# A change to a kernel

A Trainium2 kernel in raw Bass. Each change is traced through the code before it is run; then its result is given, and at the end why.

## The inputs

From the reference program:

~~~python
kernel_name = 'mk_conv_attn_hybrid_d2_conv_nchw512_r2_9337fd'
~~~

The reference program's inputs, by name, type and shape:

~~~text
x: float32 [4, 256, 32, 32]
L0_conv_gn_weight: float32 [256]
L0_conv_gn_bias: float32 [256]
L0_conv_qkv_w: float32 [768, 256]
L0_conv_qkv_b: float32 [768]
L0_conv_out_w: float32 [256, 256]
L0_conv_out_b: float32 [256]
L1_attn_qW1: float32 [256, 256]
L1_attn_qW2: float32 [256, 256]
L1_attn_kW1: float32 [256, 256]
L1_attn_kW2: float32 [256, 256]
L1_attn_vW1: float32 [256, 256]
L1_attn_vW2: float32 [256, 256]
L1_attn_aWq: float32 [256, 256]
L1_attn_aWk: float32 [256, 256]
L1_attn_aWv: float32 [256, 256]
L1_attn_Wout: float32 [256, 256]
L1_ffn_gate_w: float32 [256, 8]
L1_ffn_w1: float32 [8, 256, 1024]
L1_ffn_b1: float32 [8, 1024]
L1_ffn_w2: float32 [8, 1024, 256]
L1_ffn_b2: float32 [8, 256]
L1_ffn_ln_g: float32 [256]
L1_ffn_ln_b: float32 [256]
~~~

## The kernel

This version passes the check below. Parts that the changes do not touch are left out, as marked.

~~~python
from contextlib import ExitStack
import concourse.bass as bass
from concourse import mybir
P = 128
ALU = mybir.AluOpType
ACT = mybir.ActivationFunctionType
AXX = mybir.AxisListType.X
F32 = mybir.dt.float32
F32R = mybir.dt.float32r
I32 = mybir.dt.int32
PASSES = ((0, 0), (0, 1), (1, 0))
Q1, K1, V1, AQ, AK, SQ, VO, VA, QA, KA, VB = range(11)
DIRECT = 5
def at(turn, per_turn, n):
    return turn * per_turn + n
def hybrid_block_kernel(nc, x, q_w, k_w, v_w, oT, q_b, v_b, out_b, gn, W1, W2T, a_qk, a_vT, Wout,
                        gate_w, w1, b1, w2, b2, ln_g, ln_b, out):
    B, C, T = x.shape
    KC = C // P
    NT = T // P
    HALF = 512
    NH = T // HALF
    TOK = B * T
    TILES = TOK // P
    E = gate_w.shape[1]
    FF = w1.shape[2]
    FC = FF // P
    GROUP = C // 32
    STEP = 256
    SUB = STEP // P
    STEPS = TOK * 2 // STEP + E
    COLS = STEPS * SUB
# ... lines 33 to 38 left out
    xf_d = nc.dram_tensor("xf_rows", (TOK, C), F32, kind="Internal").ap()
# ... lines 40 to 43 left out
    ctx = ExitStack()
    with ctx:
        def psum(name, cols):
            return ctx.enter_context(nc.psum_tensor(name, [P, cols], F32))
        def sem(name):
            return ctx.enter_context(nc.semaphore(name))
        def sb(name, shape, dt=F32, scope=ctx):
            return scope.enter_context(nc.sbuf_tensor(name, shape, dt))
        ps = psum("ps", 8 * 512)
        def bank(n, cols=512, count=1):
            return ps[:, n * 512:(n - 1 + count) * 512 + cols]
        ident = sb("ident", [P, P])
        ones = sb("ones", [P, P])
        same_group = sb("same_group", [P, P])
# ... lines 58 to 63 stand in the diff
        wh = bs("wh", [P, VB + 1, KC, C], F32R)
        wl = bs("wl", [P, VB + 1, KC, C], F32R)
# ... lines 66 to 69 left out
        g_row = bs("g_row", [P, C])
        b_row = bs("b_row", [P, C])
        gate_sb = bs("gate_sb", [P, KC, E])
        xn = bs("xn", [P, KC, T])
        xs = [bs(f"xs{i}", [P, KC, T], F32R) for i in range(2)]
        qs = [bs(f"qs{i}", [P, KC, T], F32R) for i in range(2)]
        ks = [bs(f"ks{i}", [P, KC, T], F32R) for i in range(2)]
        tok = bs("tok", [P, NT, C])
        prob = bs("prob", [P, 2, T])
        pr = [bs(f"pr{i}", [P, 2, T], F32R) for i in range(2)]
# ... lines 80 to 97 left out
        tl_eps = bs("tl_eps", [P, 2, NT])
        tl_r = bs("tl_r", [P, 2, NT])
        tl_mr = bs("tl_mr", [P, 2, NT])
        tl_nb = bs("tl_nb", [P, 2, NT])
        xf = bs("xf", [P, NT, C])
        xfT = bs("xfT", [P, KC, T])
        spare = bs("spare", [P, 1])
        here = ExitStack()
        raw = sb("raw", [P, 14, KC * C], F32, here)
        raw_vo = sb("raw_vo", [P, KC * C], F32, here)
        vb_wide = sb("vb_wide", [P, KC, P], F32, here)
        vb_col = sb("vb_col", [P, KC], F32, here)
        here.close()
        us = [[sb(f"us{n}{i}", [P, KC, T], F32R, here) for i in range(2)] for n in range(2)]
        here.close()
        x2 = sb("x2", [P, NT, C], F32, here)
        r_out = sb("r_out", [P, NT, C], F32, here)
        between = sb("between", [P, NT, C], F32, here)
        tn = sb("tn", [P, NT, C], F32, here)
        here.close()
        hold_r1 = sb("hold_r1", [P, 8192], F32, batch_scope)
        vs = [sb(f"vs{i}", [P, NT, C], F32R, here) for i in range(2)]
        here.close()
        v32 = sb("v32", [P, NT, C], F32, here)
        vk = [sb(f"vk{i}", [P, 2, C], F32R, here) for i in range(2)]
        here.close()
        hold_r2 = sb("hold_r2", [P, 4096], F32, batch_scope)
        batch_scope.close()
        route_scope = ExitStack()
        def rs(name, shape, dt=F32):
            return sb(name, shape, dt, route_scope)
        expert_of = ctx.enter_context(nc.sbuf_tensor("expert_of", [P, STEPS], I32))
        fresh = ctx.enter_context(nc.sbuf_tensor("fresh", [P, STEPS], I32))
        gather_at = sb("gather_at", [P, COLS], I32)
        scatter_at = sb("scatter_at", [P, COLS], I32)
        slot_w = sb("slot_w", [P, COLS])
# ... lines 134 to 149 stand in the diff
        cnt_i = rs("cnt_i", [P, E], I32)
        cnt_s = rs("cnt_s", [P, E], I32)
        need = rs("need", [P, E])
        ends_t = [rs(f"ends{i}", [P, E]) for i in range(2)]
# ... lines 154 to 169 stand in the diff
        at_m = rs("at_m", [P, COLS])
        route_scope.close()
        ex_scope = ExitStack()
        def es(name, shape, dt=F32):
            return sb(name, shape, dt, ex_scope)
# ... lines 175 to 186 left out
        now_g = es("now_g", [P, 2, SUB], I32)
        now_s = es("now_s", [P, 2, SUB], I32)
# ... lines 189 to 193 left out
        def signal(name):
            S[name] = sem(name)
            return S[name]
# ... lines 197 to 243 left out
        tl_out = signal("tl_out")
        tl_own = signal("tl_own")
        x2_done = signal("x2_done")
        xf_norm = signal("xf_norm")
        r_ready = signal("r_ready")
        xf_ready = signal("xf_ready")
# ... lines 250 to 259 left out
        pool_end = signal("pool_end")
        sp_end = signal("sp_end")
# ... lines 262 to 267 stand in the diff
        tables = signal("tables")
        own_r = signal("own_r")
        w1_in = [signal(f"w1_in{n}") for n in range(2)]
# ... lines 271 to 290 left out
        r_in = [signal(f"r_in{n}") for n in range(2)]
        o_mm = signal("o_mm")
# ... lines 293 to 313 stand in the diff
        HI_AT = (3, 4, 6, 7, 8, 9)
        block = ctx.enter_context(nc.Block())
# ... lines 316 to 322 left out
        def _(sp):
# ... lines 324 to 334 left out
            with nc.allow_non_contiguous_dma(reason="rows read by every partition"):
                sp.dma_start(o_row[:, :], out_b.to_broadcast((P, C))).then_inc(wa_in, 16)
# ... lines 337 to 339 left out
            with nc.allow_non_contiguous_dma(reason="rows read by every partition"):
                sp.dma_start(g_row[:, :], ln_g.to_broadcast((P, C))).then_inc(wb_in, 16)
                sp.dma_start(b_row[:, :], ln_b.to_broadcast((P, C))).then_inc(wb_in, 16)
# ... lines 343 to 354 left out
            def rows_of(b):
# ... lines 356 to 358 left out
                sp.wait_ge(xf_ready, at(b, 2, 2))
                sp.sem_inc(sp_held, 1)
                sp.dma_start(xf_t[:, bass.ds(b * NT, NT), :], xf[:, :, :]).then_inc(xf_out, 16)
# ... lines 362 to 367 left out
            sp.wait_ge(tok_out, B * 16)
            sp.wait_ge(xf_out, B * 16)
# ... lines 370 to 372 left out
            def expert_load(s, n, u, first):
# ... lines 374 to 403 left out
                sp.dma_start(b2t[:, n, :], b2[bass.ds(e, 1), :].to_broadcast((P, C))).then_inc(b_in[n], 16)
# ... lines 405 to 427 left out
        def _(pool):
# ... lines 429 to 441 left out
            wide = same_group[:, :].rearrange("p (g c) -> p g c", c=GROUP)
            make(g.affine_select(out=wide, in_=wide, compare_op=ALU.is_ge, fill=0.0,
                                 base=0, pattern=[[-GROUP, P // GROUP], [0, GROUP]], channel_multiplier=1))
            pool.wait_ge(c_made, made[0])
            make(g.affine_select(out=wide, in_=wide, compare_op=ALU.is_ge, fill=0.0, base=GROUP - 1,
                                 pattern=[[GROUP, P // GROUP], [0, GROUP]], channel_multiplier=-1))
            assert made[0] == CONSTANTS
# ... lines 449 to 452 left out
                rsqrt(gn_r[:, :], gn_var[:, :]).then_inc(gn_pow_out, 1)
            def first_norm(b, i):
# ... lines 455 to 461 stand in the diff
                    ins.then_inc(tl_own, 1)
                    pool.wait_ge(tl_own, at(b, TL_OWN, n[0]))
                def scale(which, h):
                    c = slice(4 * h, 4 * h + 4)
                    pool.wait_ge(tl_in, at(b, 4, 2 * which + h + 1))
                    own_step(rsqrt(tl_r[:, which, c], tl_eps[:, which, c]))
                    own_step(g.tensor_tensor(tl_mr[:, which, c], tl_mv[:, which, c, 0], tl_r[:, which, c], ALU.mult))
                    g.tensor_tensor(tl_nb[:, which, c], tl_mr[:, which, c], minus_one[:, 0:4],
                                    ALU.mult).then_inc(tl_out, 1)
                def stream(h):
                    c = slice(4 * h, 4 * h + 4)
                    pool.wait_ge(x2_done, at(b, 2, h + 1))
                    g.tensor_tensor(r_out[:, c, :], tok[:, c, :], x2[:, c, :], ALU.add).then_inc(r_ready, 1)
                def affine(h):
                    c = slice(4 * h, 4 * h + 4)
                    pool.wait_ge(xf_norm, at(b, 2, h + 1))
                    own_step(g.tensor_tensor(xf[:, c, :], xf[:, c, :],
                                             g_row[:, :].unsqueeze(1).to_broadcast((P, 4, C)), ALU.mult))
                    g.tensor_tensor(xf[:, c, :], xf[:, c, :],
                                    b_row[:, :].unsqueeze(1).to_broadcast((P, 4, C)), ALU.add).then_inc(xf_ready, 1)
                scale(0, 0)
# ... lines 483 to 500 stand in the diff
            group_norm(0)
            image(0, True, False)
# ... lines 503 to 510 stand in the diff
            g.iota(number_i[:, :], pattern=[[P, TILES]], base=1, channel_multiplier=1).then_inc(num_done, 1)
            g.affine_select(out=before[:, :], in_=ones[:, :], compare_op=ALU.is_gt, fill=0.0,
                            base=0, pattern=[[1, P]], channel_multiplier=-1).then_inc(num_done, 1)
# ... lines 514 to 519 stand in the diff
                    pool.wait_ge(xt_mm, at(s, 1, -1))
# ... lines 521 to 528 left out
            def scatter(s, n, first):
# ... lines 530 to 535 left out
                for h in range(SUB):
                    g.indirect_dma_start(out=acc_d, out_offset=bass.IndirectOffsetOnAxis(
                        ap=now_s[:, n, h:h + 1], axis=0), in_=y_w[:, n, h, :], in_offset=None,
                        bounds_check=TOK - 1, oob_is_err=False, compute_op=ALU.add).then_inc(added, 16)
# ... lines 540 to 548 left out
            def split_w2(s, n, u):
# ... lines 550 to 552 left out
                for f in range(4, 8):
                    pool.wait_ge(ws_act, at(s, 8, f + 1))
                    c = slice((2 * (f - 4)) * C, (2 * (f - 4) + 2) * C)
                    g.tensor_tensor(w2s[n][1][:, :, :].rearrange("p f c -> p (f c)")[:, c], w2r[:, n, c],
                                    w2s[n][0][:, :, :].rearrange("p f c -> p (f c)")[:, c].bitcast(F32),
                                    ALU.subtract).then_inc(ws_pool, 1)
# ... lines 559 to 576 left out
        def _(act):
# ... lines 578 to 587 left out
            def norm_hi(b, k):
                act.wait_ge(xn_done, at(b, KC, k + 1))
                a.copy(xs[0][:, k, :], xn[:, k, :]).then_inc(xn_hi, 1)
            def tail_norm(b, which, h):
                src, dst, ready = ((tok, x2, x2_done), (x2, xf, xf_norm))[which]
                act.wait_ge(tl_out, at(b, 4, 2 * which + h + 1))
                for j in range(4 * h, 4 * h + 4):
                    ins = a.activation(dst[:, j, :], src[:, j, :], ACT.Identity,
                                       bias=tl_nb[:, which, j:j + 1], scale=tl_r[:, which, j:j + 1])
                ins.then_inc(ready, 1)
# ... lines 598 to 601 left out
            def image(b, first, last):
# ... lines 603 to 614 left out
                def exp1(i):
# ... lines 616 to 618 left out
                    a.activation(prob[:, i % 2, :], bank(2 * (i % 2), count=2), ACT.Exp,
# ... lines 620 to 629 left out
                if first:
# ... lines 631 to 638 stand in the diff
                if first:
# ... lines 640 to 656 stand in the diff
                for gi, (kind, o, n, m) in enumerate(R):
                    w(r_mm, RG, gi + 1)
                    src = bank(R_BANKS[gi % 4])
                    if kind == "u":
                        if n_u >= 2:
                            prior = [j for j in range(gi) if R[j][0] == "u"][-2]
# ... lines 663 to 665 left out
                    elif kind == "p":
# ... lines 667 to 669 left out
                    if gi == TN_AT - 1:
                        hi_tn(1)
                    if not first and gi in (GATE_AT, GATE_AT + 1):
                        gate_columns(b - 1, gi - GATE_AT)
                def exp2(i):
# ... lines 675 to 677 left out
                    a.activation(prob[:, i % 2, :], bank(2 * (i % 2), count=2), ACT.Exp,
# ... lines 679 to 683 left out
                    a.copy(pr[0][:, i % 2, :], prob[:, i % 2, :]).then_inc(p2_hi, 1)
# ... lines 685 to 692 stand in the diff
                norm_hi(0, k)
            image(0, True, False)
            with act.Fori(1, B - 1) as b:
                image(b, False, False)
            image(B - 1, False, True)
            act.wait_ge(xf_out, (B - 1) * 16)
            for which in range(2):
                for h in range(2):
                    tail_norm(B - 1, which, h)
            for h in range(2):
                gate_columns(B - 1, h)
            act.wait_ge(xf_col, 2 * B)
            act.sem_inc(act_end, 1)
            act.wait_ge(top_done, 2)
            a.activation(exps[:, :, :], scratch[:, :, :], ACT.Exp).then_inc(exp_done, 1)
            act.wait_ge(tables, 4)
            def w_piece(s, n, u, f):
                first = isinstance(s, int) and s < 2
                if f < 4:
# ... lines 712 to 724 left out
                c = slice((f % 4) * 512, (f % 4 + 1) * 512)
# ... lines 726 to 783 left out
        def route(dve, v):
            done = [0]
            def step(ins):
                done[0] += 1
# ... lines 788 to 821 stand in the diff
            step(v.tensor_copy(prefix[0][:, 1:TILES, :], tile_n[:, 0:TILES - 1, :]))
            src, d = 0, 1
            while d < TILES:
                settle()
                step(v.tensor_copy(prefix[1 - src][:, 0:d, :], prefix[src][:, 0:d, :]))
                step(v.tensor_tensor(prefix[1 - src][:, d:, :], prefix[src][:, d:, :],
                                     prefix[src][:, :TILES - d, :], ALU.add))
                src, d = 1 - src, 2 * d
            settle()
            step(v.tensor_tensor(cnt_f[:, :], prefix[src][:, TILES - 1, :], tile_n[:, TILES - 1, :], ALU.add))
            settle()
            step(v.tensor_scalar(cnt_i[:, :], cnt_f[:, :], float(STEP - 1), None, ALU.add))
            settle()
            shift = STEP.bit_length() - 1
            step(v.tensor_single_scalar(cnt_s[:, :], cnt_i[:, :], shift, ALU.logical_shift_right))
# ... lines 837 to 841 left out
            while d < E:
                settle()
                step(v.tensor_copy(ends_t[1 - es_][:, 0:d], ends_t[es_][:, 0:d]))
                step(v.tensor_tensor(ends_t[1 - es_][:, d:], ends_t[es_][:, d:], ends_t[es_][:, :E - d], ALU.add))
                es_, d = 1 - es_, 2 * d
            settle()
            step(v.tensor_tensor(base[:, :], ends_t[es_][:, :], need[:, :], ALU.subtract))
            settle()
            step(v.tensor_scalar(base[:, :], base[:, :], float(STEP), None, ALU.mult))
            step(v.tensor_tensor(past[:, :, :], iota[:, 0:STEPS].unsqueeze(2).to_broadcast((P, STEPS, E)),
                                 ends_t[es_][:, :].unsqueeze(1).to_broadcast((P, STEPS, E)), ALU.is_ge))
            settle()
            step(v.tensor_reduce(expert_f[:, :], past[:, :, :], AXX, ALU.add))
            settle()
            v.tensor_scalar(expert_of[:, :], expert_f[:, :], float(E - 1), None, ALU.min).then_inc(tables, 1)
# ... lines 857 to 859 left out
            rank = bank(0, TILES * E).rearrange("p (t e) -> p t e", e=E)
            step(v.tensor_tensor(slot_all[:, :, :], rank, prefix[src][:, :, :], ALU.add))
# ... lines 862 to 890 stand in the diff
            settle()
            step(v.tensor_scalar(gather_at[:, :], at_f[:, :], 0.0, None, ALU.max))
            step(v.tensor_scalar(at_m[:, :], at_f[:, :], 0.0, float(SKIP), ALU.is_lt, ALU.mult))
            settle()
            v.tensor_tensor(scatter_at[:, :], at_f[:, :], at_m[:, :], ALU.add).then_inc(tables, 1)
        @block.vector
        def _(dve):
# ... lines 898 to 900 left out
            def step(ins):
                count[0] += 1
                ins.then_inc(own, 1)
            def settle():
                dve.wait_ge(own, before_turn[0] + count[0])
# ... lines 906 to 910 left out
            def first_block_weights():
                dve.wait_ge(c_made, CONSTANTS)
                dve.wait_ge(wa_in, A_IN)
                for k in range(KC):
                    v.tensor_scalar(vb_wide[:, k, :], ones[:, :], vb_col[:, k:k + 1], None,
                                    ALU.mult).then_inc(vb_ready, 1)
            def folded_lo(n):
                dve.wait_ge(w_hi, HI_AT[n])
                v.tensor_tensor(flat_l[:, FOLDS[n], :], bank(FOLD_BANK[n]), flat_h[:, FOLDS[n], :].bitcast(F32),
                                ALU.subtract).then_inc(w_lo, 1)
            def group_stats(b, at_bank, part):
# ... lines 922 to 932 left out
                elif part == 1:
# ... lines 934 to 939 left out
                    v.tensor_tensor(gn_d2[:, :], gn_d[:, :], gn_d[:, :], ALU.mult).then_inc(gn_stat, 1)
                elif part == 2:
                    w(gn_mm, 2, 2)
                    v.scalar_tensor_tensor(gn_var[:, :], bank(at_bank)[:, 8:8 + KC], GN_EPS, gn_avg[:, :, 1],
                                           ALU.add, ALU.add).then_inc(gn_pow_in, 1)
# ... lines 945 to 952 left out
            def group_apply(b, k):
                v.tensor_scalar(xn[:, k, :], xn[:, k, :], gn_s[:, k:k + 1], gn_t[:, k:k + 1],
                                ALU.mult, ALU.add).then_inc(xn_done, 1)
            def group_lo(b, k):
                dve.wait_ge(xn_hi, at(b, KC, k + 1))
                v.tensor_tensor(xs[1][:, k, :], xn[:, k, :], xs[0][:, k, :].bitcast(F32),
                                ALU.subtract).then_inc(xn_lo, 1)
# ... lines 960 to 965 left out
            def tail_stats(b, which, h):
                if which:
                    dve.wait_ge(x2_done, at(b, 2, h + 1))
                else:
                    dve.wait_ge(added2, at(b, 1, 1))
                src = (tok, x2)[which]
                c = range(4 * h, 4 * h + 4)
                for i in c:
                    step(v.bn_stats(tl_bn[:, which, i, :], src[:, i, :]))
                settle_aggr()
                for i in c:
                    step(v.bn_aggr(tl_mv[:, which, i, :], tl_bn[:, which, i, :]))
                settle()
                v.tensor_scalar(tl_eps[:, which, 4 * h:4 * h + 4], tl_mv[:, which, 4 * h:4 * h + 4, 1], LN_EPS,
                                None, ALU.add).then_inc(tl_in, 1)
# ... lines 981 to 984 left out
            def image(b, first, last):
                def w(s, per, n):
                    dve.wait_ge(s, at(b, per, n))
                def project_lo(gi):
                    w(pj_hi, PJ, gi + 1)
                    if gi < 4:
                        n, m = gi // 2, gi % 2
                        c = slice(n * HALF, (n + 1) * HALF)
                        v.scalar_tensor_tensor(qs[1][:, m, c], bank(gi), s_bias[:, m:m + 1],
                                               qs[0][:, m, c].bitcast(F32),
                                               ALU.add, ALU.subtract).then_inc(pj_lo, 1)
                    else:
                        j = gi - 4
                        v.tensor_tensor(vs[1][:, 2 * j:2 * j + 2, :].rearrange("p j c -> p (j c)"),
                                        bank(gi),
                                        vs[0][:, 2 * j:2 * j + 2, :].rearrange("p j c -> p (j c)").bitcast(F32),
                                        ALU.subtract).then_inc(pj_lo, 1)
# ... lines 1002 to 1005 left out
                def lo1(i):
                    w(pt_hi, NT, i + 1)
                    v.tensor_tensor(pr[1][:, i % 2, :], bank(4, count=2), pr[0][:, i % 2, :].bitcast(F32),
                                    ALU.subtract).then_inc(pt_lo, 1)
                    step(v.reciprocal(row_inv[:, i:i + 1], row_sum[:, i:i + 1]))
                def out1(i):
# ... lines 1012 to 1016 left out
                    v.scalar_tensor_tensor(tok[:, i, :], bank(6 + i % 2)[:, 0:C], row_inv[:, i:i + 1],
                                           tok[:, i, :], ALU.mult, ALU.add).then_inc(t_done, 1)
# ... lines 1019 to 1023 left out
                    v.tensor_scalar(ln_eps[:, i:i + 1], ln_mv[:, i, 1:2], LN_EPS, None,
                                    ALU.add).then_inc(ln_in, 1)
                def norm1(i):
                    w(ln_out, NT, i + 1)
                    v.tensor_scalar(tn[:, i, :], tok[:, i, :], ln_mv[:, i, 0:1], ln_r[:, i:i + 1],
                                    ALU.subtract, ALU.mult).then_inc(tn_tok, 1)
                def lo_tn(h):
                    w(tn_hi, 2, h + 1)
                    c = slice(h * HALF, (h + 1) * HALF)
                    v.tensor_tensor(xs[1][:, :, c], bank(2 * h, count=2).rearrange("p (k t) -> p k t", k=KC),
                                    xs[0][:, :, c].bitcast(F32), ALU.subtract).then_inc(tn_lo, 1)
                project_lo(0)
                project_lo(1)
                if not first:
                    tail_add(b - 1)
# ... lines 1039 to 1053 stand in the diff
                                    flat_h[:, 0:DIRECT, :].bitcast(F32), ALU.subtract).then_inc(w_lo, 1)
                    for n in range(2, len(FOLDS)):
                        folded_lo(n)
                for i in range(NT):
                    lo1(i)
                    if i + 2 < NT:
                        max1(i + 2)
                    if i >= 1:
# ... lines 1062 to 1069 stand in the diff
                out1(NT - 1)
                norm1(NT - 1)
                if not first:
                    w(xf_ready, 2, 0)
                    w(tok_out, 16, 0)
                n_u = 0
                for gi, (kind, o, n, m) in enumerate(R):
                    if kind != "v":
                        w(r_act, RG, gi + 1)
                    c = slice(n * HALF, (n + 1) * HALF)
                    if kind == "u":
# ... lines 1081 to 1083 left out
                        v.tensor_tensor(dst[1][:, m, c], prob[:, n_u % 2, 0:HALF], dst[0][:, m, c].bitcast(F32),
                                        ALU.subtract).then_inc(r_dve, 1)
                        n_u += 1
                    elif kind == "p":
                        v.tensor_tensor((qs, ks)[o][1][:, m, c], bank(R_BANKS[gi % 4]),
                                        (qs, ks)[o][0][:, m, c].bitcast(F32), ALU.subtract).then_inc(r_dve, 1)
# ... lines 1090 to 1101 left out
                def lo2(i):
                    w(p2_hi, NT, i + 1)
                    v.tensor_tensor(pr[1][:, i % 2, :], prob[:, i % 2, :], pr[0][:, i % 2, :].bitcast(F32),
                                    ALU.subtract).then_inc(p2_lo, 1)
                def values2(i):
# ... lines 1107 to 1111 left out
                    step(v.tensor_scalar(vk[0][:, i % 2, :], v32[:, i, :], row_inv[:, i:i + 1], None, ALU.mult))
                    settle()
                    v.scalar_tensor_tensor(vk[1][:, i % 2, :], v32[:, i, :], row_inv[:, i:i + 1],
                                           vk[0][:, i % 2, :].bitcast(F32), ALU.mult,
                                           ALU.subtract).then_inc(v2_done, 1)
# ... lines 1117 to 1119 left out
                for i in range(NT):
                    values2(i)
                    lo2(i)
                    if i + 2 < NT:
                        max2(i + 2)
# ... lines 1125 to 1132 stand in the diff
            group_stats(0, 3, 2)
            group_stats(0, 3, 3)
# ... lines 1135 to 1141 left out
            v.tensor_tensor(o_row[:, :], bank(7, C), o_row[:, :], ALU.add).then_inc(w_lo, 1)
            for k in range(KC):
                group_lo(0, k)
# ... lines 1145 to 1147 left out
            with dve.Fori(1, B - 1) as b:
                before_turn[0] = at(b - 1, OWN_IMAGE, start)
                image(b, False, False)
# ... lines 1151 to 1161 stand in the diff
            route(dve, v)
            def w_piece(s, n, u, f):
# ... lines 1164 to 1169 left out
                c = slice(f * 512, (f + 1) * 512)
                v.tensor_tensor(w1s[n][1][:, :, :].rearrange("p k f -> p (k f)")[:, c], w1r[:, n, c],
                                w1s[n][0][:, :, :].rearrange("p k f -> p (k f)")[:, c].bitcast(F32),
                                ALU.subtract).then_inc(ws_dve, 1)
            def x_lo(s, n):
                dve.wait_ge(xt_hi, at(s, 1, 1))
                v.tensor_tensor(xt[n][1][:, :, :].rearrange("p k t -> p (k t)"), bank(6),
                                xt[n][0][:, :, :].rearrange("p k t -> p (k t)").bitcast(F32),
                                ALU.subtract).then_inc(xt_lo, 1)
# ... lines 1179 to 1202 left out
            def chunks(i, n, first, last, split):
                if True:
                    s = i * 2 + n
                    for f in range(FC):
# ... lines 1207 to 1212 left out
                        v.tensor_tensor(hs[1][:, f, :], h32[:, gi % 4, :], hs[0][:, f, :].bitcast(F32),
                                        ALU.subtract).then_inc(h_lo, 1)
# ... lines 1215 to 1233 left out
        def _(pe):
            t = nc.tensor
            def three(out, left, right, first=True, last=True, **more):
                for n, (l, r) in enumerate(PASSES):
                    ins = t.matmul(out, left[l], right[r], start=first and n == 0, stop=last and n == 2, **more)
# ... lines 1239 to 1249 left out
            def group_average(b, at_bank, part):
# ... lines 1251 to 1254 left out
                             start=True, stop=True).then_inc(gn_mm, 1)
                else:
# ... lines 1257 to 1264 stand in the diff
                                              xf[:, 4 * h + j, k * P:(k + 1) * P], ident[:, :])
                    ins.then_inc(xf_mm, 1)
            def gate(b):
                for j in range(NT):
                    if j % 4 == 0:
                        pe.wait_ge(xf_col, at(b, 2, j // 4 + 1))
                    for k in range(KC):
                        ins = t.matmul(bank(0)[:, j * E:(j + 1) * E], xfT[:, k, j * P:(j + 1) * P],
# ... lines 1273 to 1288 left out
            def image(b, first, last):
# ... lines 1290 to 1316 left out
                def turn_tn(h):
                    w(tn_tok, NT, 4 * h + 4)
                    for k in range(KC):
                        for j in range(4):
                            ins = t.transpose(bank(2 * h + k)[:, j * P:(j + 1) * P],
                                              tn[:, 4 * h + j, k * P:(k + 1) * P], ident[:, :])
                    ins.then_inc(tn_mm, 1)
# ... lines 1324 to 1347 left out
                    pe.wait_ge(w_lo, 7)
                for i in range(NT):
# ... lines 1350 to 1363 stand in the diff
                        turn_tn(1)
                    if not first and gi == GATE_AT:
                        gate_turn(b - 1)
                    if not first and gi == GATE_AT + 3:
                        gate(b - 1)
                    if not last and gi in PE_GN:
                        if not first:
                            pe.wait_ge(xf_col, at(b - 1, 2, 2))
                        group_average(b + 1, GN_BANK, PE_GN[gi])
                    if gi == 0:
                        w(tn_lo, 2, 1)
                    if gi == 2:
# ... lines 1376 to 1382 stand in the diff
                        if R[gi - 4][0] == "p":
                            w(r_dve, RD, R_DVE[gi - 4])
                    if kind != "u" and R[gi - 1][:2] != R[gi][:2]:
                        w(r_dve, RD, R_DVE[max(j for j in range(gi) if R[j][:2] == ("u", o))])
# ... lines 1387 to 1391 left out
                    if kind == "u":
# ... lines 1393 to 1395 left out
                    elif kind == "p":
# ... lines 1397 to 1454 left out
            with pe.Fori(1, B - 1) as b:
                image(b, False, False)
            image(B - 1, False, True)
            pe.wait_ge(p2_exp, B * NT)
            gate_turn(B - 1)
            gate(B - 1)
            pe.wait_ge(g_mm, B)
            pe.sem_inc(pe_end, 1)
            pe.wait_ge(top_done, 3)
            pe.wait_ge(num_done, 3)
            flat = either[:, :, :].rearrange("p t e -> p (t e)")
# ... lines 1466 to 1474 stand in the diff
                pe.wait_ge(g_in[n], at(u, SUB * 16, SUB * 16))
                if not (isinstance(s, int) and s == 0):
# ... lines 1477 to 1542 left out
def kernel(**inputs):
# ... lines 1544 to 1548 left out
    B, C, H, W = x.shape
# ... lines 1550 to 1552 left out
    E, F = a["L1_ffn_b1"].shape
# ... lines 1554 to 1578 left out
~~~

## The check

Each version is built for the chip and then run in the instruction-level simulator with its race detector on. The run must end, and the outputs must be finite and agree with the reference within bounds. A version can fail by a data race, a semaphore race, a deadlock, NaN or inf, wrong values, a read of memory that it has not written, or a refusal by the build. The simulator fills memory that was never written with NaN and refuses most reads of bytes that still belong to an earlier tile. The race detector takes semaphore waits and drains, with what follows from them, as order. Queue order serves between TensorE's matmuls and transposes, except in the row-tile case below; on another engine it does not order a compute instruction's write after an earlier compute instruction's read, whatever the distance. It also counts as data races, when nothing orders them, two engines on one PSUM bank and 32-partition quadrant, reads included; two matmuls from different row tiles of one tiling mode into one bank and quadrant; and two Pool instructions in which different Q7 cores both read or both write the same 16 partitions, the cores being counted from each operand's start partition. A wait on an engine's compute instruction covers its earlier compute instructions. Most reads of SBUF or PSUM bytes last written under another tensor's name are refused, padding included.

## Change 1, to the kernel above

~~~diff
--- before.py
+++ after.py
@@ -58,6 +58,8 @@
         minus_half = sb("minus_half", [P, 8])
         minus_one = sb("minus_one", [P, 8])
         logits = sb("logits", [P, TILES, E])
+        top8 = sb("top8", [P, TILES, 8])
+        top_i = sb("top_i", [P, TILES, 8], mybir.dt.uint32)
         batch_scope = ExitStack()
         def bs(name, shape, dt=F32):
             return sb(name, shape, dt, batch_scope)
@@ -134,16 +136,14 @@
         before = rs("before", [P, P])
         iota_i = rs("iota_i", [P, P], I32)
         iota = rs("iota", [P, P])
-        top8 = rs("top8", [P, TILES, 8])
-        top_i = rs("top_i", [P, TILES, 8], mybir.dt.uint32)
-        top_f = rs("top_f", [P, TILES, 8])
+        top_f = rs("top_f", [P, 2, TILES])
         exps = rs("exps", [P, TILES, E])
         zsum = rs("zsum", [P, TILES])
         zinv = rs("zinv", [P, TILES])
-        is_top = [rs(f"is_top{k}", [P, TILES, E]) for k in range(2)]
+        is_top = rs("is_top", [P, 2, TILES, E])
         either = rs("either", [P, TILES, E])
-        scratch = rs("scratch", [P, TILES, E])
-        top_w = [rs(f"top_w{k}", [P, TILES]) for k in range(2)]
+        scratch = rs("scratch", [P, 2, TILES, E])
+        top_w = rs("top_w", [P, 2, TILES])
         prefix = [rs(f"prefix{i}", [P, TILES, E]) for i in range(2)]
         slot_all = rs("slot_all", [P, TILES, E])
         cnt_f = rs("cnt_f", [P, E])
@@ -154,16 +154,19 @@
         base = rs("base", [P, E])
         past = rs("past", [P, STEPS, E])
         expert_f = rs("expert_f", [P, STEPS])
-        slot_f = [rs(f"slot_f{k}", [P, TILES]) for k in range(2)]
-        slot_i = [rs(f"slot_i{k}", [P, TILES], I32) for k in range(2)]
-        lo_i = [rs(f"lo_i{k}", [P, TILES], I32) for k in range(2)]
-        hi_i = [rs(f"hi_i{k}", [P, TILES], I32) for k in range(2)]
-        lo_f = [rs(f"lo_f{k}", [P, TILES]) for k in range(2)]
-        hi_f = [rs(f"hi_f{k}", [P, TILES]) for k in range(2)]
+        slot_f = rs("slot_f", [P, 2, TILES])
+        slot_i = rs("slot_i", [P, 2, TILES], I32)
+        lo_i = rs("lo_i", [P, 2, TILES], I32)
+        hi_i = rs("hi_i", [P, 2, TILES], I32)
+        lo_f = rs("lo_f", [P, 2, TILES])
+        hi_f = rs("hi_f", [P, 2, TILES])
         number_i = rs("number_i", [P, TILES], I32)
         number = rs("number", [P, TILES])
-        pick_lo = rs("pick_lo", [P, 4, P])
-        pick_hi = rs("pick_hi", [P, 4, 2, COLS])
+        PICK = 8
+        pick_lo = rs("pick_lo", [P, 2 * TILES, P])
+        pick_hi = rs("pick_hi", [P, 2 * TILES, 2, COLS])
+        one_hot = rs("one_hot", [P, 2, PICK, COLS])
+        route_spare = rs("route_spare", [P, 1])
         at_f = rs("at_f", [P, COLS])
         at_g = rs("at_g", [P, COLS])
         at_s = rs("at_s", [P, COLS])
@@ -262,6 +265,8 @@
         top_done = signal("top_done")
         exp_done = signal("exp_done")
         rank_mm = signal("rank_mm")
+        digits = signal("digits")
+        pick_lo_done = signal("pick_lo_done")
         pick_done = signal("pick_done")
         pick_mm = signal("pick_mm")
         num_done = signal("num_done")
@@ -293,21 +298,24 @@
         o_act = signal("o_act")
         o_dve = signal("o_dve")
         o_out = [signal(f"o_out{n}") for n in range(2)]
-        R = [("u", 0, 0, 0), ("u", 0, 0, 1), ("u", 1, 0, 0), ("u", 1, 0, 1),
-             ("u", 0, 1, 0), ("u", 0, 1, 1), ("u", 1, 1, 0), ("u", 1, 1, 1)]
-        R += [("p", 0, n, m) for n in range(NH) for m in range(KC)]
-        R += [("u", 2, n, m) for n in range(NH) for m in range(KC)]
-        R += [("p", 1, n, m) for n in range(NH) for m in range(KC)]
+        def parts(kind, operand, half):
+            return [(kind, operand, half, m) for m in range(KC)]
+        R = (parts("u", 0, 0) + parts("u", 1, 0) + parts("p", 0, 0) + parts("p", 1, 0)
+             + parts("u", 0, 1) + parts("u", 1, 1) + parts("u", 2, 0) + parts("p", 0, 1)
+             + parts("u", 2, 1) + parts("p", 1, 1))
         R += [("v", 2, j, 0) for j in range(NT // 2)]
         RG = len(R)
         R_DVE = [sum(k != "v" for k, *_ in R[:g + 1]) for g in range(RG)]
         RD = R_DVE[-1]
         R_BANKS = (4, 5, 6, 7)
-        TN_AT = 3
-        GATE_AT = 8
-        PE_GN = {12: 0, 16: 1}
-        DVE_GN = {8: 0, 14: 1, 18: 2, 19: 3}
+        TN_AT = 5
+        H1_AT = 8
+        GATE_AT = 10
+        PE_GN = {14: 0, 18: 1}
+        DVE_GN = {10: 0, 15: 1, 18: 2, 19: 3}
         GN_BANK = 1
+        ACT_TAIL = {0: (0, 1), 3: (1, 0), 4: (1, 1)}
+        DVE_TAIL = {2: (1, 0), 3: (1, 1)}
         FOLDS = (SQ, VO, VA, QA, KA, VB)
         FOLD_BANK = (4, 5, 4, 5, 6, 7)
         FOLD_AT = (1, 2, 5, 6, 7, 8)
@@ -455,7 +463,7 @@
                 pool.wait_ge(ln_in, at(b, NT, i + 1))
                 rsqrt(ln_r[:, i:i + 1], ln_eps[:, i:i + 1]).then_inc(ln_out, 1)
             TL_OWN = 8 + 2
-            def last_norms(b, between_norms):
+            def last_norms(b, between_norms, affines=True):
                 n = [0]
                 def own_step(ins):
                     n[0] += 1
@@ -483,18 +491,20 @@
                 stream(0)
                 scale(0, 1)
                 stream(1)
+                between_norms(0)
+                between_norms(1)
                 scale(1, 0)
-                between_norms(0)
+                between_norms(2)
                 scale(1, 1)
-                between_norms(1)
-                affine(0)
-                between_norms(2)
-                affine(1)
-                assert n[0] == TL_OWN
+                if affines:
+                    affine(0)
+                    between_norms(3)
+                    affine(1)
+                assert n[0] == TL_OWN or not affines
             def image(b, first, last):
                 if not first:
                     last_norms(b - 1, lambda i: first_norm(b, i))
-                for i in range(0 if first else 3, NT):
+                for i in range(0 if first else 4, NT):
                     first_norm(b, i)
                 if not last:
                     group_norm(b + 1)
@@ -503,8 +513,8 @@
             with pool.Fori(1, B - 1) as b:
                 image(b, False, False)
             image(B - 1, False, True)
-            last_norms(B - 1, lambda i: None)
-            pool.wait_ge(xf_ready, 2 * B)
+            last_norms(B - 1, lambda i: None, affines=False)
+            pool.wait_ge(tl_out, 4 * B)
             pool.sem_inc(pool_end, 1)
             ends(pool, 1, (pe_end, act_end, dve_end, sp_end))
             g.iota(iota_i[:, :], pattern=[[1, P]], base=0, channel_multiplier=0).then_inc(num_done, 1)
@@ -514,6 +524,13 @@
             pool.wait_ge(num_done, 3)
             g.tensor_copy(iota[:, :], iota_i[:, :]).then_inc(num_done, 1)
             g.tensor_copy(number[:, :], number_i[:, :]).then_inc(num_done, 1)
+            pool.wait_ge(digits, 1)
+            for c in range(2 * TILES // PICK):
+                k, first = c * PICK // TILES, c * PICK % TILES
+                g.tensor_tensor(pick_lo[:, c * PICK:(c + 1) * PICK, :],
+                                iota[:, :].unsqueeze(1).to_broadcast((P, PICK, P)),
+                                lo_f[:, k, first:first + PICK].unsqueeze(2).to_broadcast((P, PICK, P)),
+                                ALU.is_equal).then_inc(pick_lo_done, 1)
             pool.wait_ge(tables, 4)
             def gather(s, n, first):
                 if not first:
@@ -631,8 +648,6 @@
                     act.wait_ge(w_lo, 3)
                 for gi in range(6):
                     project_hi(gi)
-                if not first:
-                    tail_norm(b - 1, 0, 0)
                 exp1(0)
                 for gi in range(6, PJ):
                     project_hi(gi)
@@ -640,17 +655,17 @@
                     act.wait_ge(wb_in, B_IN)
                     a.copy(flat_h[:, 0:DIRECT, :], raw[:, 4:4 + DIRECT, :]).then_inc(w_hi, 1)
                 else:
-                    tail_norm(b - 1, 0, 1)
+                    tail_norm(b - 1, 0, 0)
                 exp1(1)
                 if first:
                     for n in range(2, len(FOLDS)):
                         folded_hi(n)
                 for i in range(NT):
                     hi1(i)
+                    if not first and i in ACT_TAIL:
+                        tail_norm(b - 1, *ACT_TAIL[i])
                     if i + 2 < NT:
                         exp1(i + 2)
-                    if not first and i < 2:
-                        tail_norm(b - 1, 1, i)
                     if i == 6:
                         hi_tn(0)
                 n_u = 0
@@ -685,8 +700,8 @@
                 for i in range(NT):
                     exp2(i)
                     hi2(i)
-                    if not last and i in (3, 4):
-                        norm_hi(b + 1, i - 3)
+                    if not last and i in (2, 3):
+                        norm_hi(b + 1, i - 2)
             folded_hi(0)
             folded_hi(1)
             for k in range(KC):
@@ -788,34 +803,30 @@
                 ins.then_inc(own_r, 1)
             def settle():
                 dve.wait_ge(own_r, done[0])
+            def pair(a):
+                return a[:, :, :].rearrange("p k t -> p (k t)")
             def wide(a):
                 return a.unsqueeze(2).to_broadcast((P, TILES, E))
-            for t in range(TILES):
-                step(v.max(top8[:, t, :], logits[:, t, :]))
-            settle()
-            v.tensor_tensor(scratch[:, :, :], logits[:, :, :], wide(top8[:, :, 0]), ALU.subtract).then_inc(top_done, 1)
-            for t in range(TILES):
-                step(v.max_index(top_i[:, t, :], top8[:, t, :], logits[:, t, :]))
-            settle()
-            v.tensor_copy(top_f[:, :, :], top_i[:, :, :]).then_inc(top_done, 1)
+            v.tensor_tensor(scratch[:, 0, :, :], logits[:, :, :], wide(top8[:, :, 0]),
+                            ALU.subtract).then_inc(top_done, 1)
+            v.tensor_copy(top_f[:, :, :], top_i[:, :, 0:2].rearrange("p t k -> p k t")).then_inc(top_done, 1)
             dve.wait_ge(top_done, 2)
             dve.wait_ge(num_done, 5)
-            experts = iota[:, 0:E].unsqueeze(1).to_broadcast((P, TILES, E))
-            for k in range(2):
-                step(v.tensor_tensor(is_top[k][:, :, :], wide(top_f[:, :, k]), experts, ALU.is_equal))
-            settle()
-            v.tensor_tensor(either[:, :, :], is_top[0][:, :, :], is_top[1][:, :, :], ALU.add).then_inc(top_done, 1)
+            step(v.tensor_tensor(is_top[:, :, :, :].rearrange("p k t e -> p (k t) e"),
+                                 pair(top_f).unsqueeze(2).to_broadcast((P, 2 * TILES, E)),
+                                 iota[:, 0:E].unsqueeze(1).to_broadcast((P, 2 * TILES, E)), ALU.is_equal))
+            settle()
+            v.tensor_tensor(either[:, :, :], is_top[:, 0, :, :], is_top[:, 1, :, :], ALU.add).then_inc(top_done, 1)
             dve.wait_ge(exp_done, 1)
             step(v.tensor_reduce(zsum[:, :], exps[:, :, :], AXX, ALU.add))
+            for k in range(2):
+                step(v.tensor_tensor(scratch[:, k, :, :], exps[:, :, :], is_top[:, k, :, :], ALU.mult))
             settle()
             step(v.reciprocal(zinv[:, :], zsum[:, :]))
+            step(v.tensor_reduce(pair(top_w), scratch[:, :, :, :].rearrange("p k t e -> p (k t) e"), AXX, ALU.add))
+            settle()
             for k in range(2):
-                settle()
-                step(v.tensor_tensor(scratch[:, :, :], exps[:, :, :], is_top[k][:, :, :], ALU.mult))
-                settle()
-                step(v.tensor_reduce(top_w[k][:, :], scratch[:, :, :], AXX, ALU.add))
-                settle()
-                step(v.tensor_tensor(top_w[k][:, :], top_w[k][:, :], zinv[:, :], ALU.mult))
+                step(v.tensor_tensor(top_w[:, k, :], top_w[:, k, :], zinv[:, :], ALU.mult))
             dve.wait_ge(rank_mm, 1)
             tile_n = bank(1, TILES * E).rearrange("p (t e) -> p t e", e=E)
             step(v.memset(prefix[0][:, 0:1, :], 0.0))
@@ -862,29 +873,31 @@
             settle()
             step(v.tensor_tensor(slot_all[:, :, :], slot_all[:, :, :],
                                  base[:, :].unsqueeze(1).to_broadcast((P, TILES, E)), ALU.add))
+            settle()
             for k in range(2):
+                step(v.tensor_tensor(scratch[:, k, :, :], slot_all[:, :, :], is_top[:, k, :, :], ALU.mult))
+            settle()
+            step(v.tensor_reduce(pair(slot_f), scratch[:, :, :, :].rearrange("p k t e -> p (k t) e"), AXX, ALU.add))
+            settle()
+            step(v.tensor_copy(pair(slot_i), pair(slot_f)))
+            settle()
+            step(v.tensor_single_scalar(pair(lo_i), pair(slot_i), P - 1, ALU.bitwise_and))
+            step(v.tensor_single_scalar(pair(hi_i), pair(slot_i), 7, ALU.logical_shift_right))
+            settle()
+            v.tensor_copy(pair(lo_f), pair(lo_i)).then_inc(digits, 1)
+            step(v.tensor_copy(pair(hi_f), pair(hi_i)))
+            settle()
+            for c in range(2 * TILES // PICK):
+                k, t = c * PICK // TILES, slice(c * PICK % TILES, c * PICK % TILES + PICK)
+                step(v.tensor_tensor(one_hot[:, c % 2, :, :], iota[:, 0:COLS].unsqueeze(1).to_broadcast((P, PICK, COLS)),
+                                     hi_f[:, k, t].unsqueeze(2).to_broadcast((P, PICK, COLS)), ALU.is_equal))
                 settle()
-                step(v.tensor_tensor(scratch[:, :, :], slot_all[:, :, :], is_top[k][:, :, :], ALU.mult))
+                step(v.tensor_tensor(pick_hi[:, c * PICK:(c + 1) * PICK, 0, :], one_hot[:, c % 2, :, :],
+                                     number[:, t].unsqueeze(2).to_broadcast((P, PICK, COLS)), ALU.mult))
+                step(v.tensor_tensor(pick_hi[:, c * PICK:(c + 1) * PICK, 1, :], one_hot[:, c % 2, :, :],
+                                     top_w[:, k, t].unsqueeze(2).to_broadcast((P, PICK, COLS)), ALU.mult))
                 settle()
-                step(v.tensor_reduce(slot_f[k][:, :], scratch[:, :, :], AXX, ALU.add))
-                settle()
-                step(v.tensor_copy(slot_i[k][:, :], slot_f[k][:, :]))
-                settle()
-                step(v.tensor_single_scalar(lo_i[k][:, :], slot_i[k][:, :], P - 1, ALU.bitwise_and))
-                step(v.tensor_single_scalar(hi_i[k][:, :], slot_i[k][:, :], 7, ALU.logical_shift_right))
-                settle()
-                step(v.tensor_copy(lo_f[k][:, :], lo_i[k][:, :]))
-                step(v.tensor_copy(hi_f[k][:, :], hi_i[k][:, :]))
-            settle()
-            for j in range(2 * TILES):
-                t, k = j // 2, j % 2
-                if j >= 4:
-                    dve.wait_ge(pick_mm, j - 3)
-                v.tensor_scalar(pick_lo[:, j % 4, :], iota[:, :], lo_f[k][:, t:t + 1], None, ALU.is_equal)
-                v.tensor_scalar(pick_hi[:, j % 4, 0, :], iota[:, 0:COLS], hi_f[k][:, t:t + 1],
-                                number[:, t:t + 1], ALU.is_equal, ALU.mult)
-                v.tensor_scalar(pick_hi[:, j % 4, 1, :], iota[:, 0:COLS], hi_f[k][:, t:t + 1],
-                                top_w[k][:, t:t + 1], ALU.is_equal, ALU.mult).then_inc(pick_done, 1)
+                v.memset(route_spare[:, :], 0.0).then_inc(pick_done, 1)
             dve.wait_ge(pick_mm, 2 * TILES)
             v.tensor_copy(slot_w[:, :], bank(2)[:, COLS:2 * COLS]).then_inc(tables, 1)
             step(v.tensor_scalar(at_f[:, :], bank(2)[:, 0:COLS], -1.0, None, ALU.add))
@@ -1039,15 +1052,15 @@
                 project_lo(2)
                 project_lo(3)
                 project_lo(4)
-                if not first:
-                    tail_stats(b - 1, 0, 0)
                 project_lo(5)
                 max1(0)
                 if not first:
-                    tail_stats(b - 1, 0, 1)
+                    tail_stats(b - 1, 0, 0)
                 project_lo(6)
                 project_lo(7)
                 max1(1)
+                if not first:
+                    tail_stats(b - 1, 0, 1)
                 if first:
                     dve.wait_ge(w_hi, 5)
                     v.tensor_tensor(flat_l[:, 0:DIRECT, :], raw[:, 4:4 + DIRECT, :],
@@ -1062,8 +1075,8 @@
                         out1(i - 1)
                     if i >= 2:
                         norm1(i - 2)
-                    if not first and i < 2:
-                        tail_stats(b - 1, 1, i)
+                    if not first and i in DVE_TAIL:
+                        tail_stats(b - 1, *DVE_TAIL[i])
                     if i == 6:
                         lo_tn(0)
                 norm1(NT - 2)
@@ -1125,8 +1138,8 @@
                     if not last:
                         if i in (1, 2):
                             group_apply(b + 1, i - 1)
-                        if i in (4, 5):
-                            group_lo(b + 1, i - 4)
+                        if i in (3, 4):
+                            group_lo(b + 1, i - 3)
             group_stats(0, 3, 0)
             first_block_weights()
             group_stats(0, 3, 1)
@@ -1151,11 +1164,32 @@
                 assert count[0] == OWN_IMAGE, count[0]
             before_turn[0], count[0] = start + (B - 2) * OWN_IMAGE, 0
             image(B - 1, False, True)
+            settle()
+            def tops(tiles):
+                for t in tiles:
+                    step(v.max(top8[:, t, :], logits[:, t, :]))
+                settle()
+                for t in tiles:
+                    step(v.max_index(top_i[:, t, :], top8[:, t, :], logits[:, t, :]))
             tail_add(B - 1)
-            for which in range(2):
-                for h in range(2):
-                    tail_stats(B - 1, which, h)
+            tail_stats(B - 1, 0, 0)
+            tail_stats(B - 1, 0, 1)
+            tail_stats(B - 1, 1, 0)
+            tops(range(0, NT))
+            tail_stats(B - 1, 1, 1)
+            tops(range(NT, 2 * NT))
+            for h in range(2):
+                c = slice(4 * h, 4 * h + 4)
+                dve.wait_ge(xf_norm, 2 * (B - 1) + h + 1)
+                step(v.tensor_tensor(xf[:, c, :], xf[:, c, :],
+                                     g_row[:, :].unsqueeze(1).to_broadcast((P, 4, C)), ALU.mult))
+                settle()
+                v.tensor_tensor(xf[:, c, :], xf[:, c, :],
+                                b_row[:, :].unsqueeze(1).to_broadcast((P, 4, C)), ALU.add).then_inc(xf_ready, 1)
+            tops(range(2 * NT, 3 * NT))
             gate_read(B - 1)
+            settle()
+            tops(range(3 * NT, 4 * NT))
             settle()
             dve.sem_inc(dve_end, 1)
             ends(dve, 1, (pe_end, act_end, sp_end, pool_end))
@@ -1257,8 +1291,8 @@
                     t.matmul(bank(at_bank)[:, 8:8 + KC], same_group[:, :], gn_d2[:, :],
                              start=True, stop=True).then_inc(gn_mm, 1)
             def gate_turn(b):
-                pe.wait_ge(xf_ready, at(b, 2, 2))
                 for h in range(2):
+                    pe.wait_ge(xf_ready, at(b, 2, h + 1))
                     for k in range(KC):
                         for j in range(4):
                             ins = t.transpose(bank(2 * h + k)[:, j * P:(j + 1) * P],
@@ -1350,14 +1384,14 @@
                     turn1(i)
                     if i + 2 < NT:
                         scores(i + 2, qs, xs, s_mm)
-                    if i == NT - 2:
-                        turn_tn(0)
                     if i == 1:
                         w(pj_lo, PJ, PJ)
                         if first:
                             pe.wait_ge(w_lo, 9)
                     if i >= 1:
                         mix1(i - 1)
+                    if i == NT - 2:
+                        turn_tn(0)
                 mix1(NT - 1)
                 for gi, (kind, o, n, m) in enumerate(R):
                     if gi == TN_AT:
@@ -1376,7 +1410,7 @@
                         w(t_done, NT, 7)
                     if gi == 3:
                         w(t_done, NT, 8)
-                    if gi == 4:
+                    if gi == H1_AT:
                         w(tn_lo, 2, 2)
                     if gi >= 4:
                         w(r_act, RG, gi - 3)
@@ -1466,9 +1500,11 @@
             t.matmul(bank(0, TILES * E), before[:, :], flat, start=True, stop=True)
             t.matmul(bank(1, TILES * E), ones[:, :], flat, start=True, stop=True).then_inc(rank_mm, 1)
             for j in range(2 * TILES):
-                pe.wait_ge(pick_done, j + 1)
-                t.matmul(bank(2, 2 * COLS), pick_lo[:, j % 4, :],
-                         pick_hi[:, j % 4, :, :].rearrange("p a c -> p (a c)"),
+                if j % PICK == 0:
+                    pe.wait_ge(pick_lo_done, j // PICK + 1)
+                    pe.wait_ge(pick_done, j // PICK + 1)
+                t.matmul(bank(2, 2 * COLS), pick_lo[:, j, :],
+                         pick_hi[:, j, :, :].rearrange("p a c -> p (a c)"),
                          start=(j == 0), stop=(j == 2 * TILES - 1)).then_inc(pick_mm, 1)
             pe.wait_ge(tables, 4)
             def x_turn(s, n, u):
~~~

### Trace

1. The hunks, in order.
- `top8` and `top_i` move from the route scope to `ctx`.
- Route buffers are merged to `[P, 2, ...]`. `pick_lo` and `pick_hi` grow from 4 slots to `2 * TILES`; `one_hot` and `route_spare` are new.
- Semaphores `digits` and `pick_lo_done` are added.
- `R` is reordered; `TN_AT` 3→5, `H1_AT` = 8, `GATE_AT` 8→10; `PE_GN`, `DVE_GN`, `ACT_TAIL` and `DVE_TAIL` are set.
- Pool: `last_norms` interleaves differently, the last image loses its `affine`, and Pool builds `pick_lo`.
- ACT: `tail_norm` and `norm_hi` move.
- DVE `route`: paired operations, chunks of 8. DVE image: `tail_stats` and `group_lo` move. After the last image come `tops` and the affine.
- PE: `gate_turn` waits per half, `turn_tn(0)` moves behind `mix1(5)`, the `tn_lo` 2 wait moves to gi 8, and the pick matmuls read one slot each.

2. Sizes. `tops(range(3 * NT, 4 * NT))` and NT = 8 give TILES = 32, B = 4, T = 1024. Taking C = 256 (KC = 2) and E = 8 gives COLS = 80. `pick_lo` takes 32,768 bytes and `pick_hi` 40,960, in a scope that reuses the batch area, whose `wh` and `wl` alone take 45,056. The batch peak grows by only 2,048 bytes (`top8`, `top_i`), and its total cannot be formed from the printed lines.

3. Pool against DVE in a middle image. Does `between_norms(0)` ahead of `scale(1, 0)` lock?
- Pool `first_norm(0)` needs `ln_in` 1, from `out1(0)` at DVE i = 1. DVE gave `tl_in` 1 and 2 before its loop, and ACT gives `x2_done` 2 at i = 0.
- `first_norm(1)` needs `out1(1)` at i = 2, which stands before `tail_stats(b - 1, 1, 0)`.
- `scale(1, 0)` needs that `tail_stats`. `first_norm(2)` needs `out1(2)` at i = 3, and `scale(1, 1)` then needs `tail_stats(…, 1, 1)` in the same trip.
- ACT `tail_norm(1, 1)` at i = 4 follows `hi1(4)`, so DVE `lo1(4)` is not held and `out1(3)` reaches `first_norm(3)`.
The chain moves on every trip.

4. `turn_tn(0)` at PE i = 6 writes banks 0 and 1. `turn1(6)` precedes it and takes `exp1(6)`'s result, so those banks have been read. `mix1(5)` needs `lo1(5)`, and ACT reaches `hi_tn(0)` after `hi1(6)`, whose input is already issued. No cycle appears there.

5. The new `R` by index: u0h0 0,1; u1h0 2,3; p0h0 4,5; p1h0 6,7; u0h1 8,9; u1h1 10,11; u2h0 12,13; p0h1 14,15; u2h1 16,17; p1h1 18,19; v 20–23. With `PE_GN` {14, 18} and `DVE_GN` {10, 15, 18, 19}, each statistic precedes its average and each average precedes its read: DVE part 2 at 18 uses PE's part placed before group 18. If u2 reuses u0's pair, u2h0 (12) follows p0h0 (4) and u2h1 (16) follows p0h1 (14). The sequence holds on that count.

6. What does moving `TN_AT` do to memory? The `here` scope is closed and refilled at one base:
- `us00, us01, us10, us11`, each `[P, KC, T]`, 8,192 bytes;
- `x2, r_out, between, tn`, each `[P, NT, C]`, 8,192 bytes.
So `us11` lies on `tn` exactly. `turn_tn(1)` reads `tn[:, 4 + j, k * P:(k + 1) * P]`, bytes 4096–8191. The lo write of a `u` group is `dst[1][:, m, c]`; for m = 1, half 0 it covers bytes 4096–6143 of its tensor.

7. Which `u` group writes `us11`? The line assigning `dst` is left out. u0 and u1 of half 0 are live together, until p0h0 and p1h0 read them, so one of them uses `us[1]` given the two pairs printed. Had u0 used it, group 1's lo write would have raced the old `turn_tn(1)` at gi 3 in the version that passes. u1 therefore uses `us[1]`, and DVE at gi = 3, ("u", 1, 0, 1), writes `us11` bytes 4096–6143.

8. Was that write protected before? With TN_AT = 3, `turn_tn(1)` stood on PE ahead of group 3. DVE's write waits `w(r_act, RG, gi + 1)` = 4, ACT waits `r_mm` 4, and `r_mm` 4 follows the transposes. The read came first. Group 2's lo write (m = 0, bytes 0–2047) lay outside the read.

9. And now? `turn_tn(1)` stands ahead of group 5. DVE's gi = 3 write waits only `r_act` 4, hence `r_mm` 4, which PE gives before groups 4 and 5. Does PE wait for that write, or the write for PE? PE at gi = 4 waits `r_act` 1 and, through `R_DVE[max(j ... ("u", o))]` with j = 1, `r_dve` 2; the write gives `r_dve` 4. At gi = 5 `turn_tn(1)` waits only `w(tn_tok, NT, 8)`, met by `norm1(7)` before the R loop. Nothing printed orders the DVE write and the PE read of bytes 4096–6143. An unseen wait on `tn_mm` 2 in the left-out `u` lines would close it, but the old order had no need of one. Image 0 already contains the pair. The Trainium skill's overview says that engines run in parallel and that unsynchronised access to the same memory is a hazard.

10. Bank side of the same move: `turn_tn(1)` uses banks 2 and 3, and `gate_turn` at gi 10 comes after the `tn_lo` 2 wait at gi 8. The `xs` half 1 read by gi 8 also has that wait. These parts are sound; the tile beneath `tn` is what was missed.

11. `norm_hi` at ACT i = 2, 3: `group_apply` at DVE i = 1, 2 precedes it, and `lo2(2)` needs only `hi2(2)`, issued before `norm_hi(b + 1, 0)`. `group_lo` at DVE i = 3, 4 needs `xn_hi` 1 and 2. Both pairs resolve.

12. Tail and route. The last `affine` moves to DVE on `xf_norm` 7 and 8, raising `xf_ready` to 8; PE waits per half. `tops` settles between `max` and `max_index`, and a final `settle()` precedes `dve_end`. `pick_lo` on Pool waits `digits` 1 after `lo_f` and `num_done` 3 for `iota_i`, but `iota` itself is Pool's own copy (`num_done` 4): each Q7 core writes and reads its own 16 partitions, and `digits` comes after DVE's `num_done` 5 wait, which orders it. `pick_done` comes after a `settle()`, so PE sees `pick_hi`.

13. Weighing. The ordering loss in step 9 lies in every image and is met in the first one. On some schedules the write could land before the read, giving wrong values, but the pair is unordered on all of them. The forecast is a data race between DVE's `us11` write at gi 3 and PE's `tn` read in `turn_tn(1)`.

Verdict before the run: it fails with a data race (chance of passing: 7 in 100).

### Result

The version was refused by the build.

~~~text
AssertionError: tensor_tensor on nc.gpsimd: is_equal with in0 dt.float32, in1 dt.float32 and out dt.float32 has no Pool-engine datapath: with a floating-point out the Pool engine runs only pow, or add, subtract and mult on floating-point inputs (neuron-cc: NCC_IBIR766 "the Pool engine only supports pow/add/subtract/mult for float TensorTensor", or NCC_IXCG966 / NCC_IXCG083 when in0 is a 32- or 64-bit integer); use nc.vector.tensor_tensor
  line 1612, in kernel: hybrid_block_kernel(nc, **aps)
  line 435, in hybrid_block_kernel: @block.gpsimd
  line 530, in _: g.tensor_tensor(pick_lo[:, c * PICK:(c + 1) * PICK, :],
~~~

## Trying a fix

The message refuses `is_equal` with float32 inputs and output in `g.tensor_tensor` at line 530, the `pick_lo` build that the change put on Pool. All four chunks have that form. DVE already runs the same comparison for `one_hot`, so `pick_lo` belongs there; its `step` precedes the `settle()` before `pick_done`, which then covers both operands, so `digits` and `pick_lo_done` fall away. The refusal stopped the build before two more printed slips. `scratch` became `[P, 2, TILES, E]`, yet ACT's Exp still reads `scratch[:, :, :]` into the three-dimensional `exps`, while DVE has filled only part 0. And step 9 likely holds: with `TN_AT` 5, `turn_tn(1)` reads `tn` without order against the group 3 write. `TN_AT` 3 puts that read ahead of `r_mm` 4.

~~~diff
--- before.py
+++ after.py
@@ -266,6 +266,4 @@
         exp_done = signal("exp_done")
         rank_mm = signal("rank_mm")
-        digits = signal("digits")
-        pick_lo_done = signal("pick_lo_done")
         pick_done = signal("pick_done")
         pick_mm = signal("pick_mm")
@@ -309,5 +307,5 @@
         RD = R_DVE[-1]
         R_BANKS = (4, 5, 6, 7)
-        TN_AT = 5
+        TN_AT = 3
         H1_AT = 8
         GATE_AT = 10
@@ -525,11 +523,4 @@
             g.tensor_copy(iota[:, :], iota_i[:, :]).then_inc(num_done, 1)
             g.tensor_copy(number[:, :], number_i[:, :]).then_inc(num_done, 1)
-            pool.wait_ge(digits, 1)
-            for c in range(2 * TILES // PICK):
-                k, first = c * PICK // TILES, c * PICK % TILES
-                g.tensor_tensor(pick_lo[:, c * PICK:(c + 1) * PICK, :],
-                                iota[:, :].unsqueeze(1).to_broadcast((P, PICK, P)),
-                                lo_f[:, k, first:first + PICK].unsqueeze(2).to_broadcast((P, PICK, P)),
-                                ALU.is_equal).then_inc(pick_lo_done, 1)
             pool.wait_ge(tables, 4)
             def gather(s, n, first):
@@ -720,5 +711,5 @@
             act.sem_inc(act_end, 1)
             act.wait_ge(top_done, 2)
-            a.activation(exps[:, :, :], scratch[:, :, :], ACT.Exp).then_inc(exp_done, 1)
+            a.activation(exps[:, :, :], scratch[:, 0, :, :], ACT.Exp).then_inc(exp_done, 1)
             act.wait_ge(tables, 4)
             def w_piece(s, n, u, f):
@@ -885,9 +876,12 @@
             step(v.tensor_single_scalar(pair(hi_i), pair(slot_i), 7, ALU.logical_shift_right))
             settle()
-            v.tensor_copy(pair(lo_f), pair(lo_i)).then_inc(digits, 1)
+            step(v.tensor_copy(pair(lo_f), pair(lo_i)))
             step(v.tensor_copy(pair(hi_f), pair(hi_i)))
             settle()
             for c in range(2 * TILES // PICK):
                 k, t = c * PICK // TILES, slice(c * PICK % TILES, c * PICK % TILES + PICK)
+                step(v.tensor_tensor(pick_lo[:, c * PICK:(c + 1) * PICK, :],
+                                     iota[:, :].unsqueeze(1).to_broadcast((P, PICK, P)),
+                                     lo_f[:, k, t].unsqueeze(2).to_broadcast((P, PICK, P)), ALU.is_equal))
                 step(v.tensor_tensor(one_hot[:, c % 2, :, :], iota[:, 0:COLS].unsqueeze(1).to_broadcast((P, PICK, COLS)),
                                      hi_f[:, k, t].unsqueeze(2).to_broadcast((P, PICK, COLS)), ALU.is_equal))
@@ -1502,5 +1496,4 @@
             for j in range(2 * TILES):
                 if j % PICK == 0:
-                    pe.wait_ge(pick_lo_done, j // PICK + 1)
                     pe.wait_ge(pick_done, j // PICK + 1)
                 t.matmul(bank(2, 2 * COLS), pick_lo[:, j, :],
~~~

DVE accepts the comparison, `num_done` 5 and the `settle()` after `hi_f` cover its inputs, and all eight chunks signal PE through `pick_done`. Exp gets matching shapes, and `turn_tn(1)` again precedes group 3. No space is added. The risk is in what the refusal hid: the moved tail work, the reordered `R` against left-out waits on `us` and `xs`, and own-semaphore counts. Passing is a little less likely than not. Chance of passing: 48 in 100.

The patched version passed the check.

The run confirms that the version with all edits passes; it was not run on a chip. For the check, the patch cures the refusal. It gives up Pool's `pick_lo` work beside DVE, and `TN_AT` 5. "All four chunks" is false: 64 slots over `PICK` 8 give eight. The `scratch` and `TN_AT` edits were not run alone, and the latter guesses at the left-out `dst` line, so its race is unproven.

## Why change 1 failed

The builder's assertion gives the deciding rule: with a floating-point out, Pool's `tensor_tensor` runs only pow, or add, subtract and mult on floating-point inputs. It is raised while the program is being built, so waits and memory order play no part. Before the change, the comparison was DVE's `v.tensor_scalar(pick_lo[:, j % 4, :], ...)`, outside that rule.

On a chip. The build refuses this version, so no program exists and nothing reaches a chip.

The trace in hindsight. Step 12 visited the faulty operation and examined only its order: "`pick_lo` on Pool waits `digits` 1 after `lo_f`". It assumed that Pool could run the operation. The printed types are float, and the other printed Pool `tensor_tensor` calls use only `ALU.mult`, `ALU.add` and `ALU.subtract`; the comparison was a new kind there, moved from DVE's `tensor_scalar`. That contrast should have raised the question.

Step 12 also skipped `a.activation(exps[:, :, :], scratch[:, :, :], ACT.Exp)`, whose input now covers twice `exps`. The patched version uses `scratch[:, 0, :, :]`; what the unmended line would have done was not run.

Steps 6 to 9 found `tn` lying on `us11`, with no printed order at group 3. The arithmetic recounts correctly, but the conclusion rests on a left-out line and the race was not run. Step 13 forecast it without asking what the build rejects. The patched version puts `TN_AT` back to 3, so its pass neither shows nor refutes that race.

To carry over. When a change moves a Vector operation to Pool, check the ALU op together with the input and output dtypes before its order: in `tensor_tensor` with a float output, this builder lets Pool run only pow, or add, subtract and mult on float inputs.
